# A change to a kernel

A Trainium2 kernel in raw Bass. Each change is traced through the code before it is run; then its result is given, and at the end why.

## The inputs

From the reference program:

~~~python
kernel_name = 'mk_gnn_ffn_d4_gnn_r8_0a086c'
~~~

The reference program's inputs, by name, type and shape:

~~~text
x: float32 [2500, 256]
src: int32 [42500]
dst: int32 [42500]
edge_attr_64: float32 [42500, 64]
L0_gnn_We: float32 [64, 256]
L0_gnn_be: float32 [256]
L0_gnn_W: float32 [256, 256]
L0_gnn_b: float32 [256]
L0_gnn_gamma: float32 [256]
L0_gnn_beta: float32 [256]
L0_ffn_Wr: float32 [256, 8]
L0_ffn_br: float32 [8]
L0_ffn_W1: float32 [8, 256, 256]
L0_ffn_b1: float32 [8, 256]
L0_ffn_g1: float32 [8, 256]
L0_ffn_be1: float32 [8, 256]
L0_ffn_m1: float32 [8, 256]
L0_ffn_v1: float32 [8, 256]
L0_ffn_W2: float32 [8, 256, 256]
L0_ffn_b2: float32 [8, 256]
L0_ffn_g2: float32 [8, 256]
L0_ffn_be2: float32 [8, 256]
L0_ffn_m2: float32 [8, 256]
L0_ffn_v2: float32 [8, 256]
L0_ffn_Wo: float32 [8, 256, 256]
L0_ffn_bo: float32 [8, 256]
L1_gnn_W: float32 [256, 256]
L1_ffn_router_w1: float32 [256, 128]
L1_ffn_router_b1: float32 [128]
L1_ffn_router_w2: float32 [128, 6]
L1_ffn_router_b2: float32 [6]
L1_ffn_expert_w1: float32 [6, 256, 256]
L1_ffn_expert_b1: float32 [6, 256]
L1_ffn_expert_w2: float32 [6, 256, 256]
L1_ffn_expert_b2: float32 [6, 256]
L1_ffn_expert_w3: float32 [6, 256, 256]
L1_ffn_expert_b3: float32 [6, 256]
L2_gnn_W1: float32 [256, 256]
L2_gnn_b1: float32 [256]
L2_gnn_W2: float32 [256, 256]
L2_gnn_att_src: float32 [256]
L2_gnn_att_dst: float32 [256]
L2_gnn_b2: float32 [256]
L2_ffn_W_gat: float32 [256, 16]
L2_ffn_att_src: float32 [4, 4]
L2_ffn_att_dst: float32 [4, 4]
L2_ffn_b_gat: float32 [16]
L2_ffn_ln_gamma: float32 [16]
L2_ffn_ln_beta: float32 [16]
L2_ffn_W1: float32 [4, 256, 512]
L2_ffn_b1: float32 [4, 512]
L2_ffn_W2: float32 [4, 512, 256]
L2_ffn_b2: float32 [4, 256]
L2_ffn_edge_index: int32 [2, 131072]
L3_gnn_W: float32 [256, 256]
L3_ffn_router_w: float32 [8, 256]
L3_ffn_w1: float32 [8, 256, 256]
L3_ffn_b1: float32 [8, 256]
L3_ffn_w2: float32 [8, 256, 256]
L3_ffn_b2: float32 [8, 256]
~~~

## The kernel

This version passes the check below. Parts that the changes do not touch are left out, as marked.

~~~python
from contextlib import ExitStack, contextmanager
import concourse.bass as bass
from concourse import mybir
F32 = mybir.dt.float32
I32 = mybir.dt.int32
ALU = mybir.AluOpType
ACT = mybir.ActivationFunctionType
AX = mybir.AxisListType.X
ds = bass.ds
N, D = 2500, 256
P, T = 125, 20
E1, K1 = 42500, 340
E2, K2, P2 = 131072, 1024, 128
ED = 64
CH = 500
NC = N // CH
# ... lines 17 to 26 left out
GR = 4
SUPER = 4
# ... lines 29 to 32 left out
def build(nc, a, out):
    ctx = ExitStack()
    with ctx:
# ... lines 36 to 43 left out
        def sem(name):
            if name.startswith(ACROSS):
                if name not in sems:
                    sems[name] = ctx.enter_context(nc.semaphore(name))
                return sems[name]
            names = sems.setdefault(here[0], [])
            if name not in names:
                names.append(name)
            return local[names.index(name)]
        X = sb("X", [P, T, D])
        Y = sb("Y", [P, 5280])
        XT = sb("XT", [128, 2, N])
        ROWS = sb("ROWS", [128, 8, N])
        WORK = sb("WORK", [128, 10240])
        IDENT = sb("IDENT", [128, 128])
# ... lines 59 to 80 left out
        PS = ctx.enter_context(nc.psum_tensor("PS", [128, 8, 512], F32))
# ... lines 82 to 95 left out
        def over_tiles(row):
            return row.unsqueeze(1).to_broadcast([P, T, row.shape[-1]])
        def over_last(col, n):
            return col.unsqueeze(2).to_broadcast([P, T, n])
# ... lines 100 to 111 left out
            def step(self, ins):
                self.go(ins)
                self.wait()
# ... lines 115 to 172 left out
        def turn_pe(pe, s, cols=0, w=None, src=None):
            def product(t):
# ... lines 175 to 177 left out
                for b in range(2):
                    ins = pe.matmul(PS[0:P, 4 + t % 4, 0:cols], XT[:, b, t * P:(t + 1) * P], w[:, b, 0:cols],
                                    start=b == 0, stop=b == 1)
                ins.then_inc(sem(s + "_prod"), 1)
            for t in range(T):
# ... lines 183 to 186 left out
                for b in range(2):
                    tile = T_IN[0:P, t % TU, b * 128:(b + 1) * 128] if src is None else src[:, t, b * 128:(b + 1) * 128]
                    ins = pe.transpose(PS[0:128, t % 4, b * P:b * P + P], tile, IDENT[0:P, 0:P])
# ... lines 190 to 194 left out
        def turn_act(act, s, evac=None):
# ... lines 196 to 198 left out
            for t in range(T):
                act.wait_ge(sem(s + "_turned"), t + 1)
                act.activation(XT[:, :, t * P:(t + 1) * P], PS[:, t % 4, 0:2 * P].rearrange("p (b n) -> p b n", b=2),
                               ACT.Copy).then_inc(sem(s + "_kept"), 1)
# ... lines 203 to 206 left out
        def stats_dve(dve, s):
# ... lines 208 to 222 left out
            st.step(dve.reciprocal(RSTD[:], C20[2][:]))
# ... lines 224 to 227 left out
        def put_norm(dve):
            return lambda t, dst: dve.tensor_scalar(dst.unsqueeze(1), X[:, ds(t, 1), :], MEAN[:, ds(t, 1)],
# ... lines 230 to 243 left out
        def spares_of(rows, n):
            return SPARES[0:rows].unsqueeze(1).to_broadcast([rows, n // SUPER, SUPER])
        def setup_sp(sp):
            load = Loads(sp, "setup_loaded")
            load.spread(X[:], a["x"].rearrange("(t p) d -> p t d", p=P))
            load(IDENT[:], a["ident"])
# ... lines 250 to 258 left out
            for c in range(2):
                spread(sp, "zeroed", sums[c][0:N, :].rearrange("(t p) d -> p t d", p=P),
                       ZERO[:, 0:AGG].unsqueeze(1).to_broadcast([P, T, AGG]))
# ... lines 262 to 269 left out
        def setup_dve(dve):
# ... lines 271 to 279 left out
            st.go(dve.tensor_copy(SROW[96:128], SPARE[96:128, 0:1].to_broadcast([32, 8])))
# ... lines 281 to 287 left out
            st.go(dve.tensor_copy(by_super(PAIR1_IDX[96:128]), SPARES[96:128].unsqueeze(1)
                                  .to_broadcast([32, K1 // SUPER, SUPER])))
# ... lines 290 to 323 left out
        def edges_sp(sp):
# ... lines 325 to 333 left out
            def zero(table, name, at):
                sp.dma_start(table[0:PAIRS, :].rearrange("(r p f) o -> r p (f o)", r=ZP, p=ZL)[ds(at, 1)]
# ... lines 336 to 352 left out
        XTF = XT[:].rearrange("p b n -> p (b n)")
# ... lines 354 to 357 left out
        def key_rows(pe, cols, n, bank):
            for q in range(SUPER):
                ins = pe.matmul(PS[0:n, bank, q * n:(q + 1) * n], cols[0:n, q:q + 1].to_broadcast([n, n]),
                                IDENT[0:n, 0:n], start=True, stop=True)
            ins.then_inc(sem("key_rows"), 1)
        def key_codes(dve, st, cols, codes, before, n, bank):
            for q in range(SUPER):
                weights = before[:, SUPER - 1 - q:2 * SUPER - 1 - q, :].rearrange("p s n -> p (s n)")
                st.go(dve.scalar_tensor_tensor(KEY_JUNK[0:n, q, 0:SUPER * n], PS[0:n, bank, 0:SUPER * n],
                                               cols[0:n, q:q + 1], weights, ALU.is_equal, ALU.mult,
                                               accum_out=codes[0:n, q:q + 1]))
        def step_keys(u, j):
            if j < GR - 1:
                at = slice(SUPER * j, SUPER * (j + 1))
                return COL2[:, u, at], CODE2[:, u, at], BEFORE2, 128
            return COLG[:, u, GR:2 * GR], CODE_P[:, u * GR:(u + 1) * GR], BEFORE1, P
        def edges_pe(pe):
# ... lines 375 to 382 left out
            def group(g, u):
# ... lines 384 to 388 left out
                for j in range(GR):
                    k, b, s = g * GR + j, j % 2, u * GR + j
                    hold(pe, "edge_coded", k + 1)
                    pe.matmul(PS[0:P, b, 0:P], COLG[0:P, u, j:j + 1].to_broadcast([P, P]), IDENT[0:P, 0:P],
# ... lines 393 to 401 left out
                    pe.matmul(PS[0:P, 2 + b, 0:D], IDENT[0:P, 0:P], GATH[0:P, s, :],
# ... lines 403 to 412 left out
        def params(eng):
            loads = [(T_W, w256("L0_gnn_W"))]
            loads += [(COLS[:, c, 0:2], a[v].rearrange("(m p) -> p m", p=128))
                      for c, v in enumerate(("L0_gnn_b", "L0_gnn_gamma", "L0_gnn_beta"))]
            loads += [(PARAMS[:, 5 * layer + q, :], cols_of(a[f"L0_ffn_{v}{layer + 1}"]))
                      for layer in (0, 1) for q, v in enumerate(("g", "be", "m", "v", "b"))]
            loads += [(W_SMALL[:, :, 0:8], w256("L0_ffn_Wr")), (PLACE[:], a["place"]),
# ... lines 420 to 424 left out
            loads += [(ROW[:, r, :], bcast(a[v], P)) for r, v in enumerate(("L2_gnn_b1", "L2_gnn_att_src",
# ... lines 426 to 428 left out
            loads += [(R16[:, q, :], bcast(a[f"L2_ffn_{v}"].rearrange("h e -> (h e)") if q < 2 else a[f"L2_ffn_{v}"], P))
                      for q, v in enumerate(("att_src", "att_dst", "b_gat", "ln_gamma", "ln_beta"))]
            assert len(loads) == N_PARAMS
            for to, what in loads:
                eng.dma_start(to, what, allow_slow_non_contiguous=True).then_inc(sem("params_loaded"), 16)
        def edges_act(act):
            act.sem_inc(sem("msg_ready"), 2)
            act.sem_inc(sem("sum_kept"), 2)
            def group(g, u):
                for j in range(GR):
# ... lines 439 to 443 left out
                    act.activation(SUMMED[0:P, s, :], PS[0:P, 4 + b, 0:AGG], ACT.Copy).then_inc(sem("sum_kept"), 1)
            for_groups(act, group)
            stage_end(act)
        def edges_dve(dve):
# ... lines 448 to 455 left out
            def group(g, u):
                at = ds(g * GR, GR) if not isinstance(g, int) else slice(0, GR)
                at2 = (ds(g * (GR * C2), GR * C2) if not isinstance(g, int) else slice(0, GR * C2))
                for j in range(GR):
# ... lines 460 to 467 left out
                    if j == GR - 1:
                        hold(dve, "edge_coded", g * GR + (GR + 2))
                        st.step(dve.scalar_tensor_tensor(SM[0:P], CODE_R[0:P, u * GR:(u + 1) * GR], float(RANK),
                                                         DMT[0:P, at], ALU.is_lt, ALU.mult))
# ... lines 472 to 481 left out
                st.go(dve.tensor_copy(PAIR1_CNT[0:P, at], CODE_P[0:P, u * GR:(u + 1) * GR]))
                st.go(dve.scalar_tensor_tensor(PAIR1_F[:, at], CODE_P[0:P, u * GR:(u + 1) * GR], float(RANK),
                                               KMS[:, at], ALU.is_lt, ALU.mult))
                st.step(dve.tensor_copy(PAIR_CNT[:, at2], CODE2[:, u, :]))
                dve.tensor_tensor(PAIR1_IDX[0:P, at], PAIR1_F[:, at], SPARES[0:P], ALU.add
# ... lines 487 to 573 left out
        def gin_dve(dve):
# ... lines 575 to 598 left out
            st.step(dve.reciprocal(COLS[:, 3, 0:2], COLS[:, 4, 0:2]))
# ... lines 600 to 608 left out
        def gin_pe(pe):
            def products(c):
                pe.wait_ge(sem("gin_kept"), 4 * c + 4)
                for m in range(2):
# ... lines 613 to 615 left out
                    for k in range(2):
                        ins = pe.matmul(PS[:, 4 + n % 4, 0:CH], T_W[:, k, m * 128:(m + 1) * 128],
                                        XT[:, k, c * CH:(c + 1) * CH], start=k == 0, stop=k == 1)
                    ins.then_inc(sem("gin_h"), 1)
            pe.wait_ge(sem("params_loaded"), 16 * N_PARAMS)
            for t in range(T):
# ... lines 622 to 625 left out
                for b in range(2):
                    ins = pe.transpose(PS[0:128, t % 4, b * P:b * P + P], XN[:, t, b * 128:(b + 1) * 128], IDENT[0:P, 0:P])
# ... lines 628 to 631 left out
            for n in range(T // 2):
# ... lines 633 to 635 left out
                for t in (2 * n, 2 * n + 1):
                    for k in range(2):
                        ins = pe.transpose(PS[0:P, n % 4, t % 2 * D + k * 128:t % 2 * D + (k + 1) * 128],
                                           XT[:, k, t * P:(t + 1) * P], IDENT[:])
                ins.then_inc(sem("gin_back"), 1)
            stage_end(pe)
        def gin_act(act):
# ... lines 643 to 649 left out
            for t in range(T):
                act.wait_ge(sem("gin_turned"), t + 1)
                act.activation(XT[:, :, t * P:(t + 1) * P], PS[:, t % 4, 0:2 * P].rearrange("p (b n) -> p b n", b=2),
                               ACT.Copy).then_inc(sem("gin_kept"), 1)
# ... lines 654 to 659 left out
            for c in range(NC):
                for m in range(2):
                    act.activation(XT[:, m, c * CH:(c + 1) * CH], O0[:, m, c * CH:(c + 1) * CH], ACT.Relu,
# ... lines 663 to 701 left out
        def experts_pe(pe, s, E, M1, three):
# ... lines 703 to 706 left out
            with pe.Fori(0, E // 2) as i:
                def first(q):
# ... lines 709 to 712 left out
                    for m in range(M1):
                        hold(pe, s + "_h1", n * M1 + (m + 1))
                        for k in range(2):
                            ins = pe.matmul(PS[:, m, 0:CH], w1[:, k, m * 128:(m + 1) * 128],
                                            XT[:, k, c * CH:(c + 1) * CH], start=k == 0, stop=k == 1)
# ... lines 718 to 753 left out
        def bias_pe(pe, s, E):
            for t in range(T):
                ins = pe.transpose(PS[0:E, t // 4, t % 4 * P:(t % 4 + 1) * P], G[:, t, 0:E], IDENT[0:P, 0:P])
# ... lines 757 to 769 left out
        def bias_act(act, s, E):
            for c in range(NC):
                act.wait_ge(sem(s + "_gt"), c + 1)
                act.activation(GATES_T[0:E, c * CH:(c + 1) * CH], PS[0:E, c, 0:CH], ACT.Copy
# ... lines 774 to 827 left out
        OUTS = [XT[:].rearrange("p b n -> p (b n)")[0:P, 0:19 * D].rearrange("p (t d) -> p t d", d=D),
# ... lines 829 to 852 left out
        def early_pe(pe):
            H1, _ = hidden(M_LATE)
            def first(n):
# ... lines 856 to 859 left out
                for m in range(M_LATE):
                    if n:
                        pe.wait_ge(sem("l2e_h"), (n - 1) * M_LATE + m + 1)
                    for k in range(2):
                        ins = pe.matmul(PS[:, m, 0:CH], w1[:, k, m * 128:(m + 1) * 128],
                                        XT[:, k, c * CH:(c + 1) * CH], start=k == 0, stop=k == 1)
# ... lines 866 to 934 left out
        def softmax_dve(dve, st, s, src, dst, E):
# ... lines 936 to 940 left out
            st.step(dve.reciprocal(C20[1][:], C20[0][:]))
# ... lines 942 to 945 left out
        def first_of_max(dve, st, src, best, onehot, E):
            st.step(dve.tensor_reduce(best, src, AX, ALU.max))
            st.step(dve.tensor_tensor(TMP[1][:, :, 0:E], src, over_last(best, E), ALU.is_equal))
            st.step(dve.tensor_tensor(TMP[1][:, :, 0:E], TMP[1][:, :, 0:E],
                                      PLACE[:, 0:E].unsqueeze(1).to_broadcast([P, T, E]), ALU.mult))
# ... lines 951 to 953 left out
        def top2_dve(dve, st, s, src, E, renormal):
# ... lines 955 to 958 left out
            if renormal:
                st.step(dve.tensor_tensor(C20[2][:], C20[0][:], C20[1][:], ALU.add))
                st.step(dve.tensor_scalar(C20[2][:], C20[2][:], 1e-12, None, ALU.max))
                st.step(dve.reciprocal(C20[3][:], C20[2][:]))
                st.go(dve.tensor_tensor(C20[0][:], C20[0][:], C20[3][:], ALU.mult))
                st.step(dve.tensor_tensor(C20[1][:], C20[1][:], C20[3][:], ALU.mult))
            else:
# ... lines 966 to 969 left out
                st.step(dve.reciprocal(C20[0][:], C20[2][:]))
# ... lines 971 to 976 left out
        def l0f_norm_dve(dve):
            st = stats_dve(dve, "l0f")
            turn_dve(dve, "l0f", put_norm(dve))
            for layer in (0, 1):
# ... lines 981 to 985 left out
                st.step(dve.reciprocal(v, flat(WORK, 2300, 16)))
# ... lines 987 to 999 left out
        def evac_to(act, dst):
            return lambda t, ps: act.activation(dst[:, ds(t, 1), :], ps[:, 0:dst.shape[-1]].unsqueeze(1), ACT.Copy)
# ... lines 1002 to 1048 left out
        def dinv_dve(dve, st, s, loops):
# ... lines 1050 to 1053 left out
            st.step(dve.reciprocal(C20[2][:], C20[1][:]))
# ... lines 1055 to 1058 left out
        def gcn_norm_dve(dve, s, loops):
            st = stats_dve(dve, s)
            dinv_dve(dve, st, s, loops)
            turn_dve(dve, s, put_norm(dve),
                     lambda t, ps: dve.tensor_scalar(Y256[:, ds(t, 1), :], ps[:, 0:D].unsqueeze(1),
# ... lines 1064 to 1088 left out
        def l1f_norm_pe(pe):
            turn_pe(pe, "l1f")
            pe.wait_ge(sem("l1f_kept"), T)
            for c in range(NC):
                for k in range(2):
                    ins = pe.matmul(PS[:, 2 + c % 2, 0:CH], RW1[:, k, :], XT[:, k, c * CH:(c + 1) * CH],
# ... lines 1095 to 1104 left out
        def l1f_norm_act(act):
            stats_act(act, "l1f")
            turn_act(act, "l1f")
            for c in range(NC):
# ... lines 1109 to 1112 left out
                act.activation(LG[:, 4 * c:4 * c + 4, 0:6],
                               PS[0:P, 4 + c % 2, 0:32].rearrange("p (j e) -> p j e", e=8)[:, :, 0:6],
                               ACT.Copy).then_inc(sem("l1f_logits"), 1)
# ... lines 1116 to 1152 left out
        def rows_pe(pe, s, rows):
            for n in range(len(rows) * NC):
# ... lines 1155 to 1157 left out
                for j in range(4):
                    t = n % NC * 4 + j
                    ins = pe.matmul(PS[0:P, n % 8, j * P:(j + 1) * P], src[:, t:t + 1].to_broadcast([P, P]),
                                    IDENT[0:P, 0:P], start=True, stop=True)
                ins.then_inc(sem(s + "_spread"), 1)
            stage_end(pe)
        def rows_act(act, s, rows):
            for n in range(len(rows) * NC):
                act.wait_ge(sem(s + "_spread"), n + 1)
                act.activation(rows[n // NC][1][:, n % NC * CH:(n % NC + 1) * CH], PS[0:P, n % 8, 0:CH], ACT.Copy
# ... lines 1168 to 1177 left out
        XT_FLAT = XT[:].rearrange("p b n -> p (b n)")
        BLOCKS = {1: [[flat(WORK, b * N, HT2, 2 * P)] for b in range(4)],
                  2: [[flat(v, at + c * N, HT2, 2 * P) for c in range(2)] for v, at in
# ... lines 1181 to 1183 left out
        def nbmax_sp(sp, s, tables, kept):
            bufs = BLOCKS[len(tables)]
            nb = len(bufs)
            def load(m):
# ... lines 1188 to 1190 left out
                for table, to in zip(tables, bufs[m % nb]):
                    spread(sp, f"{s}_blocks{m % nb}", to, table[0:PAIRS, :].rearrange("(t p n) o -> p t (n o)", p=P, n=N)
# ... lines 1193 to 1206 left out
        def nbmax_pe(pe, s, n_tables):
            bufs = BLOCKS[n_tables]
            for n in range(UNITS_N):
# ... lines 1210 to 1214 left out
                for j in range(HT2):
                    for c in range(n_tables):
                        ins = pe.matmul(PS[0:P, 3 * b + j // 4, j % 4 * P:(j % 4 + 1) * P],
                                        bufs[m % len(bufs)][c][0:P, j, b * P:(b + 1) * P], IDENT[0:P, 0:P],
# ... lines 1219 to 1223 left out
        def nbmax_act(act, s, heads, masks, kept):
            for n in range(UNITS_N):
# ... lines 1226 to 1231 left out
                for to, blocks in ((masks[n % 4][:, 0:2 * CH].rearrange("p (c n) -> p c n", n=CH), PS[0:P, b:b + 2, 0:CH]),
                                   (masks[n % 4][:, 2 * CH:HALF], PS[0:P, b + 2, 0:HALF - 2 * CH])):
                    act.activation(to, blocks, ACT.Relu, bias=CONST[0:P, 0:1], scale=-BIG
                                   ).then_inc(sem(s + "_mask"), 1)
            stage_end(act)
        def nbmax_dve(dve, s, heads, masks):
            st = Steps(dve, s + "_steps")
            for n in range(UNITS_N):
                t, g = unit_of(n)
                at = lambda g: (n // 4 % 2 * 4 + g * 2 + n % 2) * heads
                dve.wait_ge(sem(s + "_mask"), 2 * n + 2)
                for h in range(heads):
# ... lines 1244 to 1246 left out
                    st.go(dve.tensor_tensor_reduce(junk, ROWS[0:P, h, g * HALF:(g + 1) * HALF], masks[n % 4], 1.0, -BIG,
                                                   ALU.subtract, ALU.max, MXS[:, at(g) + h:at(g) + h + 1]))
                if g:
                    st.wait()
                    st.go(dve.tensor_tensor(GAT[2][:, t, 0:heads], MXS[:, at(0):at(0) + heads],
                                            MXS[:, at(1):at(1) + heads], ALU.max))
# ... lines 1253 to 1287 left out
        def l2c_sp(sp):
            for h, (t0, tn) in enumerate(THIRDS):
# ... lines 1290 to 1296 left out
        def l2c_act(act):
            for h, (t0, tn) in enumerate(THIRDS):
# ... lines 1299 to 1305 left out
        def l2c_dve(dve):
# ... lines 1307 to 1309 left out
            for h, (t0, tn) in enumerate(THIRDS):
# ... lines 1311 to 1338 left out
        def l2c_pe(pe):
            pe.sem_inc(sem("l2c_used"), UNITS)
            for h, (t0, tn) in enumerate(THIRDS):
# ... lines 1342 to 1353 left out
        def l2c_after(dve):
            def after(st, h):
# ... lines 1356 to 1359 left out
                st.step(dve.reciprocal(C20[1][:, 0:tn], C20[0][:, 0:tn]))
# ... lines 1361 to 1398 left out
        def l2j_sp(sp):
            for n in range(NC * T):
# ... lines 1401 to 1405 left out
                for table, to in zip(pairs2, J_IN[n % 3]):
                    spread(sp, f"l2j_at{n % 3}", to, rows_of(table)[t:t + 1, :, c * CH:(c + 1) * CH]
                           .rearrange("t p n -> p (t n)"))
            stage_end(sp)
        def l2j_pe(pe):
            def count(n):
# ... lines 1412 to 1414 left out
                for q in range(2):
                    ins = pe.matmul(PS[0:P, COUNT_BANKS[n % 2], 0:CH], IDENT[0:P, 0:P], J_IN[n % 3][q][0:P],
# ... lines 1417 to 1427 left out
            def back(c):
                pe.wait_ge(sem("l2j_kept"), c + 1)
                if c:
                    pe.wait_ge(sem("l2j_taken"), c)
                for j in range(4):
                    ins = pe.transpose(PS[0:P, BACK_BANK, j * 128:(j + 1) * 128], J_OUT[:, j * P:(j + 1) * P], IDENT[:])
                ins.then_inc(sem("l2j_back"), 1)
            count(0)
            for n in range(NC * T):
                if n + 1 < NC * T:
                    count(n + 1)
                if n >= T and n % T == 3:
                    back(n // T - 1)
                values(n)
            back(NC - 1)
            stage_end(pe)
        def l2j_act(act):
            def keep(c):
                act.wait_ge(sem("l2j_used"), T * (c + 1))
                if c:
                    act.wait_ge(sem("l2j_back"), c)
                act.activation(J_OUT, PS[:, OUT_BANKS[c % 2], 0:CH], ACT.Copy).then_inc(sem("l2j_kept"), 1)
            def take(c):
                act.wait_ge(sem("l2j_back"), c + 1)
                act.activation(S5[:, 4 * c:4 * c + 4], PS[0:P, BACK_BANK, :]
                               .rearrange("p (j h e) -> p j h e", h=4, e=32)[:, :, :, 0:5], ACT.Copy
# ... lines 1454 to 1461 left out
            for n in range(NC * T):
# ... lines 1463 to 1472 left out
                if c and t == 1:
                    keep(c - 1)
                if c and t == 4:
                    take(c - 1)
            keep(NC - 1)
# ... lines 1478 to 1485 left out
        def l2j_dve(dve):
# ... lines 1487 to 1494 left out
            def prob(n):
                dve.wait_ge(sem("l2j_exp"), 4 * n + 4)
                dve.wait_ge(sem("l2j_counted"), n + 1)
                dve.scalar_tensor_tensor(J_E[n % 3], J_E[n % 3], 1.0,
                                         PS[0:P, COUNT_BANKS[n % 2], 0:CH].unsqueeze(1).to_broadcast([P, 4, CH]),
# ... lines 1500 to 1506 left out
        def scores_dve(dve):
# ... lines 1508 to 1510 left out
            spread = lambda v: v.unsqueeze(3).to_broadcast([P, T, 4, 4])
# ... lines 1512 to 1515 left out
            st.step(dve.reciprocal(GAT[4][:], GAT[3][:]))
# ... lines 1517 to 1526 left out
            st.step(dve.reciprocal(C20[3][:], C20[2][:]))
# ... lines 1528 to 1539 left out
        H, DH = 8, 32
# ... lines 1541 to 1545 left out
        ONES_32 = ROWS[0:P, 3, 192:192 + DH]
# ... lines 1547 to 1550 left out
        def group(g, n=DH):
            return slice(DH * g, DH * g + n)
        def l3_norm_dve(dve):
# ... lines 1554 to 1557 left out
            st.go(dve.tensor_copy(IDENT_B, IDENT[:]))
            st.step(dve.tensor_scalar(NIDENT_B, IDENT[:], -1.0, None, ALU.mult))
            turn_dve(dve, "l3g", put_norm(dve))
            stage_end(dve)
        def l3_norm_pe(pe):
# ... lines 1563 to 1565 left out
            for n in range(2 * NC):
# ... lines 1567 to 1569 left out
                for k in range(2):
                    ins = pe.matmul(PS[:, n % 8, 0:CH], T_W[:, k, m * 128:(m + 1) * 128],
                                    XT[:, k, c * CH:(c + 1) * CH], start=k == 0, stop=k == 1)
                ins.then_inc(sem("l3g_hp"), 1)
            stage_end(pe)
        def l3_norm_act(act):
            stats_act(act, "l3g")
            turn_act(act, "l3g", evac_to(act, Y256))
            for n in range(2 * NC):
                act.wait_ge(sem("l3g_hp"), n + 1)
                act.activation(HT[:, n // NC, n % NC * CH:(n % NC + 1) * CH], PS[:, n % 8, 0:CH], ACT.Copy
                               ).then_inc(sem("l3g_h"), 1)
            stage_end(act)
        def scores3(pe, m, t, c, banks, last):
            for g in range(G4):
                ins = pe.matmul(PS[0:P, banks[g], 0:CH], HT[group(g), m, t * P:(t + 1) * P],
                                HT[group(g), m, c * CH:(c + 1) * CH], start=True, stop=last)
            return ins
        def l3_max_sp(sp):
            for t in range(T):
                if t >= 4:
                    sp.wait_ge(sem("l3m_s"), 2 * NC * (t - 3))
                spread(sp, f"l3m_mask{t % 4}", MASK_IN[t % 4], mask_t[t])
            stage_end(sp)
        def l3_max_pe(pe):
            for n in range(T * 2 * NC):
                t, m, c = n // (2 * NC), n // NC % 2, n % NC
                banks = [G4 * (n % 2) + g for g in range(G4)]
                if n >= 2:
                    pe.wait_ge(sem("l3m_read"), n - 1)
                scores3(pe, m, t, c, banks, False)
                if m == 0 and c == 0:
                    pe.wait_ge(sem(f"l3m_mask{t % 4}"), LOADED * (t // 4 + 1))
                for g in range(G4):
                    ins = pe.matmul(PS[0:P, banks[g], 0:CH], NIDENT_B[0:P, 0:P],
                                    MASK_IN[t % 4][0:P, c * CH:(c + 1) * CH], start=False, stop=True)
                ins.then_inc(sem("l3m_s"), 1)
            stage_end(pe)
        def l3_max_dve(dve):
            def tile_max(t):
                dve.wait_ge(sem("l3m_read"), 2 * NC * (t + 1))
                for m in range(2):
                    at = H * NC * (t % 2) + m * G4 * NC
                    ins = dve.tensor_reduce(MX3[:, t, m * G4:m * G4 + G4], MXS[:, at:at + G4 * NC]
                                            .rearrange("p (c g) -> p g c", g=G4), AX, ALU.max)
                ins.then_inc(sem("l3m_max"), 1)
            for n in range(T * 2 * NC):
                t, m, c = n // (2 * NC), n // NC % 2, n % NC
                dve.wait_ge(sem("l3m_s"), n + 1)
                if m == 0 and c == 0 and t >= 2:
                    dve.wait_ge(sem("l3m_max"), t - 1)
                b, at = G4 * (n % 2), H * NC * (t % 2) + (m * NC + c) * G4
                dve.tensor_reduce(MXS[:, at:at + G4], PS[0:P, b:b + G4, 0:CH], AX, ALU.max
                                  ).then_inc(sem("l3m_read"), 1)
                if m == 0 and c == 0 and t:
                    tile_max(t - 1)
            tile_max(T - 1)
            st = Steps(dve, "l3m_steps")
            dve.wait_ge(sem("l3m_max"), T)
            st.step(dve.tensor_scalar(TMP[0][:], MX3[:], -BIG / 2, -1.0, ALU.is_gt, ALU.mult))
            st.step(dve.tensor_tensor(TMP[1][:], MX3[:], TMP[0][:], ALU.mult))
            for q in range(3):
                st.step(dve.tensor_copy(NEG[q], TMP[1][:]))
                if q < 2:
                    st.step(dve.tensor_tensor(TMP[1][:], TMP[1][:], NEG[q], ALU.subtract))
            stage_end(dve)
        def l3_rows_pe(pe):
            for n in range(H * NC):
                h, c = n // NC, n % NC
                skip = DH * (h % G4)
                if n >= 8:
                    pe.wait_ge(sem(f"l3r_kept{n % 2}"), (n - 8) // 2 + 1)
                for j in range(4):
                    at = 96 + ((c * 4 + j) * H + h) * 3
                    ins = pe.matmul(PS[0:skip + 3, n % 8, j * P:(j + 1) * P], NEGS[:, at - skip:at + 3],
                                    IDENT_B[0:P, 0:P], start=True, stop=True)
                ins.then_inc(sem("l3r_spread"), 1)
            stage_end(pe)
        def max_row(n):
            h, c = n // NC, n % NC
            rows = group(h % G4, 3)
            return NEG_ROW[rows, h // G4, c * CH:(c + 1) * CH], PS[rows, n % 8, 0:CH]
        def l3_rows_act(act):
            for n in range(0, H * NC, 2):
                act.wait_ge(sem("l3r_spread"), n + 1)
                act.activation(*max_row(n), ACT.Copy).then_inc(sem("l3r_kept0"), 1)
            stage_end(act)
        def l3_rows_dve(dve):
            for n in range(1, H * NC, 2):
                dve.wait_ge(sem("l3r_spread"), n + 1)
                dve.tensor_copy(*max_row(n)).then_inc(sem("l3r_kept1"), 1)
# ... lines 1661 to 1673 stand in the diff
                if n >= 4:
                    sp.wait_ge(sem("l3a_prob"), 2 * (n - 3))
                spread(sp, f"l3a_at{n % 4}", A3[n % 4],
                       rows_of(pairs1)[t:t + 1, :, c * CH:(c + 1) * CH].rearrange("t p n -> p (t n)"))
            stage_end(sp)
# ... lines 1679 to 1686 stand in the diff
                    ins = pe.matmul(PS[0:P, banks[g], 0:CH], ONES_B[group(g, 3), 0:P],
                                    NEG_ROW[group(g, 3), m, c * CH:(c + 1) * CH], start=False, stop=True)
                ins.then_inc(sem("l3a_s"), 1)
# ... lines 1690 to 1695 stand in the diff
                        ins = pe.matmul(PS[group(g), bank, 0:CH], lhsT, E3[(2 * n + g // 2) % 8][:, g % 2, :],
# ... lines 1697 to 1712 stand in the diff
            values(units - 1)
# ... lines 1714 to 1719 stand in the diff
                    act.wait_ge(sem("l3a_used"), n - 3)
                for q in (2 * n, 2 * n + 1):
# ... lines 1722 to 1740 stand in the diff
                dve.wait_ge(sem(f"l3a_at{n % 4}"), LOADED * (n // 4 + 1))
                for q in (2 * n, 2 * n + 1):
                    dve.wait_ge(sem("l3a_exp"), q + 1)
# ... lines 1744 to 1754 stand in the diff
            st = stats_dve(dve, "l3f")
            turn_dve(dve, "l3f", put_norm(dve))
            st.step(dve.tensor_tensor(Y256, X[:], over_last(MEAN[:], D), ALU.subtract))
            st.step(dve.tensor_tensor(Y256, Y256, over_last(RSTD[:], D), ALU.mult))
            st.step(dve.tensor_tensor(X[:], X[:], Y256, ALU.add))
            dve.wait_ge(sem("l3f_out"), T)
            softmax_dve(dve, st, "l3f", LG[:], LG[:], 8)
            top2_dve(dve, st, "l3f", LG[:], 8, True)
            stage_end(dve)
        def l3f_norm_act(act):
            stats_act(act, "l3f")
            turn_act(act, "l3f", evac_to(act, LG[:]))
            exp_act(act, "l3f", "_sm", TMP[1][:], TMP[0][:])
            stage_end(act)
        def idle(*engines):
            for eng in engines:
                stage_end(eng)
        w256 = lambda name: a[name].rearrange("(k p) n -> p k n", p=128)
        block = ctx.enter_context(nc.Block())
        @block.sync
        def _(sp):
            here[0] = 0
            def leave(done):
                for c in range(NC):
                    done(c)
                    spread(sp, "stage_stored", out.rearrange("(t p) d -> p t d", p=P)[:, 4 * c:4 * c + 4, :],
                           X[:, 4 * c:4 * c + 4, :])
            setup_sp(sp)
            edges_sp(sp)
            gin_sp(sp)
            idle(sp)
            experts_sp(sp, "l0e", 8, 2, ("L0_ffn_W1", "L0_ffn_W2", "L0_ffn_Wo"), "L0_ffn_bo", then="L1_gnn_W")
            idle(sp)
            sp.wait_ge(sem("pairs_added"), 16 * K1)
            table_sp(sp, "l1g", pairs1)
            idle(sp)
            experts_sp(sp, "l1e", 6, 2, ("L1_ffn_expert_w1", "L1_ffn_expert_w2", "L1_ffn_expert_w3"), "L1_ffn_expert_b3", then="L2_gnn_W1")
            idle(sp)
            table_sp(sp, "l2a", pairs1, "L2_gnn_W2")
            idle(sp)
            idle(sp)
            nbmax_sp(sp, "l2m", [pairs1], True)
            idle(sp)
            idle(sp)
            l2c_sp(sp)
            idle(sp)
            early_sp(sp, ("L2_ffn_W1", "L2_ffn_W2"))
            idle(sp)
            for c in range(2):
                sp.wait_ge(sem(f"pairs2_added{c}"), 16 * K2 // 2)
            nbmax_sp(sp, "l2h", pairs2, False)
            idle(sp)
            idle(sp)
            l2j_sp(sp)
            outs_sp(sp)
            gated_sp(sp, "L2_ffn_b2", "L3_gnn_Wt")
            idle(sp)
            l3_max_sp(sp)
            idle(sp)
            l3_att_sp(sp)
            idle(sp)
            experts_sp(sp, "l3e", 8, 2, ("L3_ffn_w1", "L3_ffn_w2"), "L3_ffn_b2", leave)
            sp.wait_ge(sem("stage_stored"), LOADED * NC)
        @block.gpsimd
        def _(pool):
            here[0] = 0
            edges_pool(pool)
            pairs_pool(pool)
            l2j_pool(pool)
        @block.scalar
        def _(act):
            here[0] = 0
            stats_act(act, "ln0")
            stage_end(act)
            edges_act(act)
            gin_act(act)
            l0f_norm_act(act)
            experts_act(act, "l0e", 8, 2, True, ACT.Relu, [ECOL[:, 0], ECOL[:, 2]], [ECOL[:, 1], ECOL[:, 3]])
            gcn_norm_act(act, "l1n")
            idle(act)
# ... lines 1835 to 1929 left out
def layout(inputs):
# ... lines 1931 to 1937 left out
    before = np.arange(128)
    arrays["tri"] = (1 + RANK * (before[None, :] < before[:, None])).astype(np.float32)
    arrays["spare"] = np.stack([N + before, PAIRS + before], 1).astype(np.float32)
    arrays["place"] = np.tile(np.arange(8, 0, -1, dtype=np.float32), (P, 1))
# ... lines 1942 to 1954 left out
~~~

## The check

Each version is built for the chip and then run in the instruction-level simulator with its race detector on. The run must end, and the outputs must be finite and agree with the reference within bounds. A version can fail by a data race, a semaphore race, a deadlock, NaN or inf, wrong values, a read of memory that it has not written, or a refusal by the build. The simulator fills memory that was never written with NaN and refuses most reads of bytes that still belong to an earlier tile. The race detector takes semaphore waits and drains, with what follows from them, as order. Queue order serves between TensorE's matmuls and transposes, except in the row-tile case below; on another engine it does not order a compute instruction's write after an earlier compute instruction's read, whatever the distance. It also counts as data races, when nothing orders them, two engines on one PSUM bank and 32-partition quadrant, reads included; two matmuls from different row tiles of one tiling mode into one bank and quadrant; and two Pool instructions in which different Q7 cores both read or both write the same 16 partitions, the cores being counted from each operand's start partition. A wait on an engine's compute instruction covers its earlier compute instructions. Most reads of SBUF or PSUM bytes last written under another tensor's name are refused, padding included.

## Change 1, to the kernel above

~~~diff
--- before.py
+++ after.py
@@ -1661,13 +1661,33 @@
             stage_end(dve)
         E3 = [flat(WORK, q * 2 * CH, 2, CH)[0:P] for q in range(8)]
         A3 = [flat(WORK, 8000 + u * CH, CH) for u in range(4)]
-        R3, O3 = XT[:, 0, 0:CH], XT[:, 0, CH:2 * CH]
+        O3, R3 = XT[:, 0, 0:CH], XT[:, 0, CH:2 * CH]
+        Q3, B3 = XT[0:P, 1, 0:16], XT[0:P, 1, 16:16 + CH + 12]
         SUM_BANK, ONE_BANK = 6, 7
         def unit(n):
             k, t = n // T, n % T
             return k // NC, k % NC, t
+        BACK_AT = 3
+        def backs_before(n):
+            return max(0, (n - BACK_AT) // T)
         def pair_banks(q):
-            return 2 * (q % 3)
+            return 2 * ((q + backs_before(q // 2)) % 3)
+        def back_banks(k):
+            return 2 * ((2 * ((k + 1) * T + BACK_AT) + k) % 3)
+        def banks_free(pe, at):
+            order = at - 3
+            if order < 0:
+                return
+            for k in range(2 * NC - 1):
+                place = 2 * ((k + 1) * T + BACK_AT) + k
+                if order == place:
+                    pe.wait_ge(sem("l3a_taken"), k + 1)
+                    return
+                if order < place:
+                    break
+            else:
+                k = 2 * NC - 1
+            pe.wait_ge(sem("l3a_exp"), order - k + 1)
         def l3_att_sp(sp):
             for n in range(2 * NC * T):
                 m, c, t = unit(n)
@@ -1679,8 +1699,8 @@
         def l3_att_pe(pe):
             def scores(n):
                 m, c, t = unit(n)
-                if n:
-                    pe.wait_ge(sem("l3a_exp"), 2 * n - 1)
+                for q in (2 * n, 2 * n + 1):
+                    banks_free(pe, q + backs_before(n))
                 banks = [pair_banks(2 * n + g // 2) + g % 2 for g in range(G4)]
                 scores3(pe, m, t, c, banks, False)
                 for g in range(G4):
@@ -1690,6 +1710,8 @@
             def values(n):
                 m, c, t = unit(n)
                 pe.wait_ge(sem("l3a_prob"), 2 * n + 2)
+                if t == 0 and n:
+                    pe.wait_ge(sem("l3a_kept"), 2 * (n // T))
                 for bank in (SUM_BANK, ONE_BANK):
                     for g in range(G4):
                         lhsT = Y256[:, t, m * 128 + DH * g:m * 128 + DH * g + DH] if bank == SUM_BANK else ONES_32
@@ -1697,16 +1719,18 @@
                                         start=t == 0, stop=t == T - 1, skip_group_check=True)
                 ins.then_inc(sem("l3a_used"), 1)
             def back(k):
-                pe.wait_ge(sem("l3a_o"), k + 1)
-                for j in range(4):
-                    ins = pe.transpose(PS[0:P, ONE_BANK, j * 128:(j + 1) * 128], O3[:, j * P:(j + 1) * P], IDENT[:])
+                banks_free(pe, 2 * ((k + 1) * T + BACK_AT) + k)
+                pe.wait_ge(sem("l3a_kept"), 2 * (k + 1))
+                for b, v in enumerate((O3, R3)):
+                    for j in range(4):
+                        ins = pe.transpose(PS[0:P, back_banks(k) + b, j * 128:(j + 1) * 128], v[:, j * P:(j + 1) * P],
+                                           IDENT[:])
                 ins.then_inc(sem("l3a_back"), 1)
             units = 2 * NC * T
             for n in range(units):
+                if n >= T and n % T == BACK_AT:
+                    back(n // T - 1)
                 scores(n)
-                if n >= T and n % T == 2:
-                    back(n // T - 1)
-                    pe.wait_ge(sem("l3a_taken"), n // T)
                 if n >= 2:
                     values(n - 2)
             values(units - 2)
@@ -1714,6 +1738,12 @@
             back(2 * NC - 1)
             stage_end(pe)
         def l3_att_act(act):
+            def keep(k):
+                act.wait_ge(sem("l3a_used"), T * (k + 1))
+                if k:
+                    act.wait_ge(sem("l3a_back"), k)
+                for to, bank in ((O3, SUM_BANK), (R3, ONE_BANK)):
+                    act.activation(to, PS[:, bank, 0:CH], ACT.Copy).then_inc(sem("l3a_kept"), 1)
             for n in range(2 * NC * T):
                 act.wait_ge(sem("l3a_s"), n + 1)
                 if n >= 4:
@@ -1722,19 +1752,24 @@
                     b = pair_banks(q)
                     act.activation(E3[q % 8], PS[0:P, b:b + 2, 0:CH], ACT.Exp, scale=float(DH) ** -0.5
                                    ).then_inc(sem("l3a_exp"), 1)
+                if n >= T and n % T == 1:
+                    keep(n // T - 1)
+            keep(2 * NC - 1)
             stage_end(act)
         def l3_att_dve(dve):
             st = Steps(dve, "l3a_steps")
-            def divide(k):
-                dve.wait_ge(sem("l3a_used"), T * (k + 1))
-                st.step(dve.tensor_scalar(R3, PS[:, ONE_BANK, 0:CH], 1e-30, None, ALU.max))
-                st.step(dve.reciprocal(R3, R3))
-                dve.tensor_tensor(O3, PS[:, SUM_BANK, 0:CH], R3, ALU.mult).then_inc(sem("l3a_o"), 1)
             def add(k):
                 m, c, _ = unit(k * T)
                 dve.wait_ge(sem("l3a_back"), k + 1)
+                b = back_banks(k)
+                sums_in = PS[0:P, b + 1, :].rearrange("p (q e) -> p q e", e=DH)[:, :, 0]
+                st.step(dve.tensor_scalar(Q3, sums_in, 1e-30, None, ALU.max))
+                st.step(dve.reciprocal(Q3, Q3))
+                st.step(dve.tensor_tensor(B3.rearrange("p (q e) -> p q e", e=DH),
+                                          PS[0:P, b, :].rearrange("p (q e) -> p q e", e=DH),
+                                          Q3.unsqueeze(2).to_broadcast([P, 16, DH]), ALU.mult))
                 x = X[:, 4 * c:4 * c + 4, m * 128:(m + 1) * 128]
-                dve.tensor_tensor(x, x, PS[0:P, ONE_BANK, :].rearrange("p (j e) -> p j e", e=128), ALU.add
+                dve.tensor_tensor(x, x, B3.rearrange("p (j e) -> p j e", e=128), ALU.add
                                   ).then_inc(sem("l3a_taken"), 1)
             for n in range(2 * NC * T):
                 k, t = n // T, n % T
@@ -1744,11 +1779,8 @@
                     dve.scalar_tensor_tensor(E3[q % 8], E3[q % 8], 1.0,
                                              A3[n % 4][0:P].unsqueeze(1).to_broadcast([P, 2, CH]), ALU.min, ALU.mult
                                              ).then_inc(sem("l3a_prob"), 1)
-                if k and t == 1:
-                    divide(k - 1)
-                if k and t == 2:
+                if k and t == BACK_AT:
                     add(k - 1)
-            divide(2 * NC - 1)
             add(2 * NC - 1)
             stage_end(dve)
         def l3f_norm_dve(dve):
~~~

### Trace

1. The hunks, in order.
 - Hunk 1: O3 and R3 swap places in `XT[:, 0, ...]`; new `Q3` (16 columns) and `B3` (512 columns) in `XT[0:P, 1, ...]`. `pair_banks` now counts backs; `backs_before`, `back_banks` and `banks_free` are new, and touch PS banks 0 to 5, `l3a_taken` and `l3a_exp`.
 - Hunk 2: `scores` waits through `banks_free` for both pairs.
 - Hunk 3: `values` waits `l3a_kept` at t == 0.
 - Hunk 4: `back` uses two banks of the ring, transposes O3 and R3, and is issued before `scores` at n % T == 3.
 - Hunk 5: a new ACT `keep` copies banks 6 and 7 into O3 and R3.
 - Hunk 6: DVE `divide` goes away; `add` does the division after the transposes.
 - Hunk 7: the calls of `divide` go; `add` moves to t == 3.

2. Constants: `NC = N // CH` = 2500 // 500 = 5 and T = 20, so `units` = 200. Score pairs are q = 0 to 399. Backs are k = 0 to 9.

3. Does the ring numbering match the issue order? `backs_before(n)` is max(0, (n - 3) // 20): 0 for n up to 22, 1 from n = 23. Pair 45 (n = 22) has order 45; `back(0)` has order 2 * 23 + 0 = 46; pair 46 (n = 23) has order 47. On PE, `back(0)` stands before `scores(23)`, so the order is dense. Banks: 45 % 3 = 0 gives 0-1, 46 % 3 = 1 gives 2-3, 47 % 3 = 2 gives 4-5. The numbering holds here.

4. Does `banks_free` wait for the right previous user? For pair 3, at = 3, order = 0, place of k = 0 is 46, so break with k = 0 and wait exp 1: pair 0, right. For `back(0)`, at = 46, order 43, exp 44: pair 43, right. For pair 48 (n = 24), at = 49, order 46 equals the place, so it waits `l3a_taken` 1, right. For pair 49, at = 50, order 47, k = 1 at the break, exp 47 - 1 + 1 = 47: pair 46, right.

5. Middle waits: can keep, back and add block each other? ACT at n = 21 runs `keep(0)` after its two exps and waits `l3a_used` 20. PE issues `values(19)` at iteration 21, after `scores(21)`, and needs prob 40, which DVE gives after exp of pairs 38 and 39. That is reached. `values(20)` at iteration 22 waits `l3a_kept` 2, which `keep(0)` gives without a back wait. `back(0)` at iteration 23 needs exp 44 and kept 2, both reached. DVE runs `add(0)` after its probs of n = 23, which need `scores(23)`, issued after `back(0)` with waits exp 45 and 46 only. `scores(24)` then waits taken 1. `keep(1)` at n = 41 waits back 1, already given. No cycle in the steady state.

6. Is a PSUM bank shared by two engines at once? Banks 6 and 7 are read by `keep` after used 20 (k + 1), and rewritten by `values` at t == 0 after kept 2 * (n // T). Ordered. Banks 2-3 for `back(0)` are read by DVE after `l3a_back` 1; the next writer, pair 48, waits taken 1, posted by the last DVE instruction of `add`, behind stepped reads. Ordered.

7. SBUF: O3 and R3 are rewritten by `keep(k)` after `l3a_back` k, so after the transposes that read them. B3 is read by the final `tensor_tensor` of `add(k)`, which has no step after it. Is the next write of B3 ordered after that read? DVE queue order does not give it. PE waits `l3a_taken` k + 1 before a later score pair, ACT exps that pair and DVE waits that exp before `add(k + 1)`. Closed through that chain. Whether another live view sits in `XT[:, 1, 0:528]` during this stage is decided by left-out lines (1541 to 1550) and stays open.

8. Operands: the transposes take [128, 125] with IDENT into `PS[0:P, bank, 128 columns]`, four to a bank of 512 fp32, which fits. `sums_in` picks every 32nd column, 16 values; B3 is 512 wide, 16 by 32. Each DVE instruction takes one PSUM tensor input, inside the limit the Trainium skill's PSUM page gives. The ones product repeats each sum over its 32 rows, so the first column of each group serves. Dividing after the transpose is the same arithmetic.

9. The last trip. After the loop PE runs `values(198)`, `values(199)` and `back(9)`. `back` opens with `banks_free(pe, 2 * ((k + 1) * T + BACK_AT) + k)`, for k = 9: 2 * (200 + 3) + 9 = 415. But the last pair, q = 399, has `backs_before(199)` = 196 // 20 = 9 and order 408. The next dense order is 409; 415 pretends that units 200, 201 and 202 were scored first. The bank is not the problem: 415 % 3 = 1 and 409 % 3 = 1, both banks 2-3.

10. What does the wait become? order = 415 - 3 = 412. The loop tries k = 0 to 8; the place of k = 8 is 2 * 183 + 8 = 374. 412 equals no place and is below none, so the `else` sets k = 9. The line `pe.wait_ge(sem("l3a_exp"), order - k + 1)` waits for 412 - 9 + 1 = 404.

11. Can `l3a_exp` reach 404? Its only increment is on ACT's `act.activation(E3[q % 8], ...)`, once per q in `(2 * n, 2 * n + 1)` for n = 0 to 199: 400 in all. The printed body of `l3_att_act` has no initial `sem_inc`, and `keep` raises `l3a_kept`. DVE's own highest wait agrees with 400: q + 1 for q = 399. So 404 is never met. A leftover value from an earlier stage would be no intended supply, and the printed lines show none.

12. What stands behind it? PE stops before the last transposes, so `l3a_back` stays at 9, and DVE's `add(9)` waits for 10 for ever. ACT's `keep(9)` waits used 200 and back 9, both reached, so ACT goes on to `stage_end` while PE and DVE never arrive. The other backs are safe: for k = 8, at = 374, order 371, the place of k = 7 is 333, k = 8 at the break, exp 364, which is pair 363, already scored before n = 183.

13. Weighing: the ring, keep and add are ordered as far as printed, and the values come out the same. The one certain fault, on every schedule, is the final `back(9)` waiting for 404 of 400 exps. A clash of Q3/B3 with an unseen view is only possible. The forecast is a hang at the end of the attention stage.

Verdict before the run: it deadlocks (chance of passing: 3 in 100).

### Result

The version deadlocked.

~~~text
DeadlockException: Deadlock detected!
simulate(): machine quiescent with 9 timeline(s) still parked — deadlock:
  Core 0: PE waits for DVE, DVE waits for PE.
  The program has branches, so an instruction said to be still to come may never run.
  Core 0: PE is stuck at I-35243 (EventSemaphore, just before kernel.py:1726): local6 (Sem106) is 400 and must be >= 404. DVE I-22062 (EventSemaphore, just before kernel.py:940) would add 1, but comes 60 instructions after I-21912, where DVE is stuck; 5 more instructions would add to it.
  Core 0: DVE is stuck at I-21912 (TensorScalarPtr, kernel.py:1766): local9 (Sem109) is 9 and must be >= 10. PE I-35251 (Matmult, kernel.py:1726) would add 1, but comes 8 instructions after I-35243, where PE is stuck; 40 more instructions would add to it.
  Core 0: ACT is stuck at I-14956 (Drain, just before kernel.py:227): stage_go (Sem143) is 29 and must be >= 30. SP I-2540 (ISA, kernel.py:129) would add 1, but SP is stuck at it; 2 more instructions would add to it.
  Core 0: SP is stuck at I-2540 (ISA, kernel.py:129): stage_done (Sem142) is 118 and must be >= 120. ACT I-15041 (Drain, just before kernel.py:773) would add 1, but comes 45 instructions after I-14956, where ACT is stuck; 9 more instructions would add to it.
  Core 0: PL is stuck at I-35877 (EventSemaphore, just after ke
~~~

## Trying a fix

Steps 9 to 11 found it: PE's stuck wait on local6, 400 against 404, is `l3a_exp` in `back(9)`; DVE's local9, 9 against 10, is `l3a_back`. A repair can give the final back order 409, in the bank choice too, so its wait counts 398.

~~~diff
--- before.py
+++ after.py
@@ -1673,6 +1673,8 @@
         def pair_banks(q):
             return 2 * ((q + backs_before(q // 2)) % 3)
+        def back_place(k):
+            return 2 * min((k + 1) * T + BACK_AT, 2 * NC * T) + k
         def back_banks(k):
-            return 2 * ((2 * ((k + 1) * T + BACK_AT) + k) % 3)
+            return 2 * (back_place(k) % 3)
         def banks_free(pe, at):
             order = at - 3
@@ -1720,5 +1722,5 @@
                 ins.then_inc(sem("l3a_used"), 1)
             def back(k):
-                banks_free(pe, 2 * ((k + 1) * T + BACK_AT) + k)
+                banks_free(pe, back_place(k))
                 pe.wait_ge(sem("l3a_kept"), 2 * (k + 1))
                 for b, v in enumerate((O3, R3)):
~~~

For k = 9 the place becomes 2 * 200 + 9 = 409, order 406, and the wait 398. That covers pair 397, the last user of banks 2-3, and 400 exps are supplied. Places for k below 9 stay as they were. The remaining risk is a fault hidden by the hang, chiefly a live view under `Q3` or `B3` on left-out lines; the printed ordering otherwise closes, so a pass is likely. Chance of passing: 90 in 100.

The patched version passed the check.

The patch cures the fault: the final back now waits for 398 exps, all of which are issued. The pass confirms that the hang is gone and that the check finds no clash under `Q3` or `B3`; the patched version was not run on a chip. Nothing of the change is given up, and no order beyond the ring's own is added. The hunk in `back_banks` alters no bank, since 415 and 409 both leave 1 modulo 3. The repair therefore did not have to touch the bank choice: by the arithmetic, the new argument to `banks_free` in `back` is what removes the hang, though neither hunk was run alone.

## Why change 1 failed

The rule, from the code and the message, is that a `wait_ge` above the total of all increments never clears. Before the change no position was projected past the last unit: `scores` waited for `2 * n - 1`, at most 397 of 400 exps, and `back` waited for `k + 1` on `l3a_o`, at most the ten that `divide` gave. A chip would hang too; the Trainium skill's page on debugging hangs lists unsatisfiable semaphore waits as a cause.

The trace in hindsight. The forecast of a deadlock was right. Steps 9 to 11 decided it and hold, and step 12 foresaw where PE, DVE and ACT would stop; the message shows SP and Pool parked as well. Step 7 left open whether another view lies in `XT[:, 1, 0:528]`, because the deciding lines are left out; the patched version passes with the same Q3 and B3, so the check meets no fault there. The ring order of steps 3 to 6 is likewise borne out by that pass, as far as the simulator goes.

To carry over. When a wait threshold is computed from a position in a numbered sequence, evaluate it at the ends of the sequence, any call issued after the loop included, and compare it with the total number of increments that the semaphore ever gets.
